# A change to a kernel

A Trainium2 kernel in raw Bass. Each change is traced through the code before it is run; then its result is given, and at the end why.

## The inputs

From the reference program:

~~~python
kernel_name = 'mk_adj_resnorm_d2_adj_r2_f394a6'
~~~

The reference program's inputs, by name, type and shape:

~~~text
x: float32 [8, 1024, 256]
adj: int32 [8, 1024, 1024]
L0_gnn_W: float32 [256, 256]
L0_gnn_b: float32 [256]
L0_gnn_attn: float32 [256, 256]
L1_gnn_attn_w: float32 [3, 512]
L1_gnn_attn_b: float32 [3]
L1_gnn_W1: float32 [3, 256, 1024]
L1_gnn_b1: float32 [3, 1024]
L1_gnn_W2: float32 [3, 1024, 256]
L1_gnn_b2: float32 [3, 256]
L1_gnn_g1: float32 [3, 256]
L1_gnn_beta1: float32 [3, 256]
L1_gnn_g2: float32 [3, 256]
L1_gnn_beta2: float32 [3, 256]
~~~

## The kernel

This version passes the check below. Parts that the changes do not touch are left out, as marked.

~~~python
from contextlib import ExitStack
import concourse.bass as bass
from concourse import mybir
P = 128
F32 = mybir.dt.float32
F32R = mybir.dt.float32r
BF16 = mybir.dt.bfloat16
I32 = mybir.dt.int32
ALU = mybir.AluOpType
ACT = mybir.ActivationFunctionType
KILO = 1024
MASKED = -1.0e30
# ... lines 13 to 15 left out
BANK = 512
MASKS = 3
G_RING = 3
P_RING = 6
LEAD = 3
VS = 3
EARLY = 6
def shapes(x, w1):
    B, N, D = x.shape
    F = w1.shape[2]
# ... lines 26 to 32 left out
    for sem, value in waits:
        eng.wait_ge(sem, value)
    eng.sem_inc(passed, 1)
def make_identity(pool, ident, done):
    pool.memset(ident[:, :], 0.0).then_inc(done, 1)
# ... lines 38 to 40 left out
class Memory:
    ALIGN = 32
    def __init__(self, nc, ctx, x, w1):
        B, N, D, _, NT, KD, _ = shapes(x, w1)
# ... lines 45 to 52 left out
        ctx.enter_context(nc.sbuf_tensor("arena", [P, (total + self.ALIGN) // 4], F32))
# ... lines 54 to 58 left out
        self.ident = self.place("ident", [P, P])
        self.A = ctx.enter_context(nc.psum_tensor("A", [P, BANK // P, BANK], F32))
        self.PT = ctx.enter_context(nc.psum_tensor("PT", [P, N], F32))
        self.Y = ctx.enter_context(nc.psum_tensor("Y", [P, BANK // P, D], F32))
# ... lines 63 to 80 left out
def first_stage(nc, ctx, mem, x, adj, W, bias, attn, aw0, x1_dram, mask_dram, w1, s_next_x):
    B, N, D, _, NT, KD, _ = shapes(x, w1)
    xr, uv = mem.x_rows, mem.uv
    stage = Stage()
    NC = N // BANK
    TC = BANK // P
# ... lines 87 to 94 left out
    def sem(name):
        return ctx.enter_context(nc.semaphore("a_" + name))
    ident = mem.ident
# ... lines 98 to 135 left out
    xo = sb("xo", [P, 2, D], F32, "rows at work")
    aw = sb("aw", [P, 2, D], F32, "rows at work")
    prod = sb("prod", [P, 2, D], F32, "rows at work")
    S = [mem.A[:, 2 * i:2 * i + 2, :].rearrange("p a n -> p (a n)") for i in range(2)]
    PT = mem.PT
    O, J = (mem.Y[:, 2 * i:2 * i + 2, :].rearrange("p a d -> p (a d)") for i in range(2))
    s_id = sem("ident")
# ... lines 143 to 173 left out
    s_z = sem("values_scaled")
# ... lines 175 to 182 left out
    s_uv = sem("uv")
# ... lines 184 to 191 left out
    def sync(sp, beside):
        def load_adj(b, k):
            sp.dma_start(adj_t[:, k % AR, :], adj[b, k * P:(k + 1) * P, :]).then_inc(s_adj[k % AR], 16)
        def load_xs(b, c):
            ts = slice(TC * c, TC * (c + 1))
            sp.dma_start(xs[:, ts, :], x[b].rearrange("(t p) d -> p t d", p=P)[:, ts, :]).then_inc(s_xs[c], 16)
# ... lines 198 to 201 left out
        def store_x1(b, k):
            sp.wait_ge(s_ln, LN * (NT * b + k + 1))
            sp.dma_start(x1_dram[b * NT + k], xo[:, k % 2, :]).then_inc(s_st[k % 2], 16)
# ... lines 205 to 251 left out
    def gpsimd(pool, beside):
# ... lines 253 to 260 left out
        def mask1_tile(b, k, start):
# ... lines 262 to 265 left out
            pool.tensor_tensor(dg, dg, ident_i[:, :], ALU.add).then_inc(s_mask, 1)
# ... lines 267 to 271 left out
        def deviation(b, k):
# ... lines 273 to 275 left out
            pool.tensor_tensor(ve[:, i:i + 1], mv[:, i, 1:2], eps[:, :], ALU.add).then_inc(s_rs, 1)
# ... lines 277 to 289 left out
    def scalar(act, beside):
# ... lines 291 to 297 left out
        def fold_hi(step, to):
            act.wait_ge(s_fold, 2 * step + 1)
            act.activation(to[0][:, :, :], mem.A[:, step, :].rearrange("p (k d) -> p k d", d=D), ACT.Copy).then_inc(s_fhi, 1)
# ... lines 301 to 355 left out
    def vector(dve, beside):
        dve.wait_ge(s_id, 2)
        dve.tensor_copy(ident_i[:, :], ident[:, :]).then_inc(s_idr, 1)
# ... lines 359 to 373 left out
        def folded_column(step, to, done):
            pair = mem.A[:, 2, 2 * KD * step:2 * KD * (step + 1)].rearrange("p (k i) -> p k i", i=2)
            dve.wait_ge(s_fold, 2 * step + 2)
            dve.tensor_copy(to[:, :], pair[:, :, 0]).then_inc(s_bias, 1)
            dve.wait_ge(s_bias, done + 1)
            dve.tensor_tensor(to[:, :], pair[:, :, 1], to[:, :], ALU.add).then_inc(s_bias, 1)
        def proj_lo(b, par, p):
# ... lines 381 to 386 left out
            elif part == 1:
                dve.scalar_tensor_tensor(yT[par][1][:, k, cs], src, shift_col[:, k:k + 1],
                                         yT[par][0][:, k, cs].bitcast(F32), ALU.add, ALU.subtract).then_inc(s_plo, 1)
# ... lines 390 to 399 left out
        def masked_scores(b, k, start):
# ... lines 401 to 407 left out
            dve.tensor_tensor_reduce(out=t[i][:, :], in0=S[i][:, :], in1=mask0[:, i, :], scale=1.0, scalar=LOWEST,
                                     op0=ALU.add, op1=ALU.max, accum_out=mx[:, i:i + 1]).then_inc(s_t, 1)
# ... lines 410 to 417 left out
        def scaled(b, k):
# ... lines 419 to 428 left out
            dve.scalar_tensor_tensor(z[:, :], out[:, 0:D], rinv[:, i:i + 1], bias_row[:, :], ALU.mult, ALU.add).then_inc(s_z, 1)
        def negative_part(b, k, start):
            n = NT * b + k
            dve.wait_ge(s_z, n + 1)
# ... lines 433 to 435 left out
        def residual_stats(b, par, k, start):
# ... lines 437 to 442 left out
            dve.wait_ge(s_z, n + 1)
            dve.scalar_tensor_tensor(y[:, i, :], z[:, :], 0.0, xr[:, par, k, :], ALU.max, ALU.add).then_inc(s_ln, 1)
            dve.wait_ge(s_ln, LN * n + 1)
            dve.wait_ge(s_ex, n + 1)
            dve.scalar_tensor_tensor(y[:, i, :], neg[:, i, :], -1.0, y[:, i, :], ALU.add, ALU.add).then_inc(s_ln, 1)
# ... lines 448 to 451 left out
        def norm(b, k, start):
# ... lines 453 to 457 left out
            if n >= 2:
                dve.wait_ge(s_uv, 2 * (n - 1))
            dve.tensor_scalar(xo[:, i, :], y[:, i, :], mv[:, i, 0:1], rstd[:, i:i + 1], ALU.subtract,
                              ALU.mult).then_inc(s_ln, 1)
        def projections(b, k):
# ... lines 463 to 466 left out
            for j in range(2):
                if n >= 1:
                    dve.wait_ge(s_uv, 2 * n - 1 + j)
                dve.scalar_tensor_tensor(prod[:, j, :], xo[:, k % 2, :], 1.0, aw[:, j, :], ALU.mult, ALU.mult,
                                         accum_out=uv[:, NC * b + k // TC, j, k % TC:k % TC + 1]).then_inc(s_uv, 1)
# ... lines 472 to 489 left out
        def emit(b, par, first, last):
            for k in range(NT):
# ... lines 492 to 496 left out
                if not last:
# ... lines 498 to 502 left out
                if not (last and k + 3 >= NT):
                    mask0_tile(b + (k + 3) // NT, (k + 3) % NT, False)
                if not (last and k + 2 >= NT):
                    masked_scores(b + (k + 2) // NT, (k + 2) % NT, False)
                if not last:
# ... lines 508 to 511 left out
                if not (last and k + 1 >= NT):
# ... lines 513 to 528 left out
    def tensor(pe, beside, line_copied):
        pe.wait_ge(s_id, 2)
        pe.wait_ge(s_w, 16)
        for k in range(KD):
            for o in range(KD):
                pe.transpose(PT[:, k * BANK + o * P:k * BANK + (o + 1) * P], w_in[:, o, k * P:(k + 1) * P],
                             ident[:, :]).then_inc(s_wt, 1)
        pe.wait_ge(s_wlo, 2)
        def fold(step, left, column, pairs):
            for k in range(KD):
                ks = slice(k * P, (k + 1) * P)
                for i in range(KD):
                    mm = split_product(pe, mem.A[:, step, k * D:(k + 1) * D], (left[0][:, i, ks], left[1][:, i, ks]),
                                       (wn[0][:, i, :], wn[1][:, i, :]), i == 0, i == KD - 1)
            mm.then_inc(s_fold, 1)
            pe.wait_ge(s_bias, 4 * step + 2)
            for k in range(KD):
                ks, at_k = slice(k * P, (k + 1) * P), 2 * (KD * step + k)
                for i in range(KD):
                    for part in range(2):
                        mm = pe.matmul(mem.A[:, 2, at_k:at_k + 2], column[part][:, i, ks], pairs[:, i, :],
                                       start=(i == 0 and part == 0), stop=(i == KD - 1 and part == 1))
            mm.then_inc(s_fold, 1)
        def project(b, par, p, start):
# ... lines 553 to 562 left out
            if part == 0:
                for q in range(TC):
                    mm = pe.transpose(out[:, q * P:(q + 1) * P], xs[:, TC * c + q, k * P:(k + 1) * P], ident[:, :])
            elif part == 1:
# ... lines 567 to 569 left out
                cs, os = slice(c * BANK, (c + 1) * BANK), slice(k * P, (k + 1) * P)
                for i in range(KD):
                    mm = split_product(pe, out[:, :], (mid[0][:, i, os], mid[1][:, i, os]),
                                       (xT[par][0][:, i, cs], xT[par][1][:, i, cs]), i == 0, i == KD - 1)
            else:
# ... lines 575 to 577 left out
                for q in range(2):
                    ts = slice((2 * g + q) * P, (2 * g + q + 1) * P)
                    for i in range(KD):
                        mm = split_product(pe, out[:, q * D:(q + 1) * D], (xT[par][0][:, i, ts], xT[par][1][:, i, ts]),
                                           (wT[0][:, i, :], wT[1][:, i, :]), i == 0, i == KD - 1)
            mm.then_inc(s_mm, 1)
        def scores(b, par, j, start):
# ... lines 585 to 589 left out
            ts = slice(j * P, (j + 1) * P)
            for c in range(NC):
                cs = slice(c * BANK, (c + 1) * BANK)
                for k in range(KD):
                    mm = split_product(pe, S[j % 2][:, cs], (yT[par][0][:, k, ts], yT[par][1][:, k, ts]),
                                       (xT[par][0][:, k, cs], xT[par][1][:, k, cs]), k == 0, k == KD - 1)
            mm.then_inc(s_s, 1)
        def transpose_probs(b, j, start):
# ... lines 598 to 600 left out
            for g in range(2):
                if not start:
                    pe.wait_ge(s_tlo, 2 * n - 1 + g)
                for q in range(TC):
                    js = slice((TC * g + q) * P, (TC * g + q + 1) * P)
                    mm = pe.transpose(PT[:, js], t[j % 2][:, js], ident[:, :])
                mm.then_inc(s_tr, 1)
        def values(b, par, k, start):
# ... lines 609 to 613 left out
            if out is J:
                pe.wait_ge(s_z, n - 1)
            elif not start:
                pe.wait_ge(s_z, n if b < B - 1 or k == 0 else n - 1)
            hi, lo = pT[k % 2]
            for j in range(NT):
                js = slice(j * P, (j + 1) * P)
                pe.matmul(out[:, 0:DE], hi[:, js], hn[par][0][:, j, :], start=(j == 0), stop=False)
                pe.matmul(out[:, 0:DE], lo[:, js], hn[par][0][:, j, :], start=False, stop=False)
                mm = pe.matmul(out[:, 0:D], hi[:, js], hn[par][1][:, j, :], start=False, stop=(j == NT - 1))
            mm.then_inc(s_pv, 1)
# ... lines 625 to 635 left out
        def emit(b, par, first, last):
            for k in range(NT):
                if not last:
                    project(b + 1, 1 - par, SLOT_OF[k][0], False)
                if not (last and k + 2 >= NT):
                    scores(b + (k + 2) // NT, par if k + 2 < NT else 1 - par, (k + 2) % NT, False)
                if not last:
                    for p in SLOT_OF[k][1:]:
                        project(b + 1, 1 - par, p, False)
                if not (last and k + 1 >= NT):
# ... lines 646 to 649 left out
    stage.sync, stage.gpsimd, stage.scalar, stage.vector, stage.tensor = sync, gpsimd, scalar, vector, tensor
    stage.tiles, stage.products, stage.quarter = B * NT, PJ, NC * KD
    stage.steps = LN
    stage.s_wt, stage.s_wlo, stage.s_mm, stage.s_plo, stage.s_s, stage.s_t = s_wt, s_wlo, s_mm, s_plo, s_s, s_t
    stage.s_tr, stage.s_tlo, stage.s_pv, stage.s_z, stage.s_ln = s_tr, s_tlo, s_pv, s_z, s_ln
    stage.s_uv, stage.s_st, stage.s_mst = s_uv, s_st, s_mst
# ... lines 656 to 658 left out
def layer_buffers(nc, ctx, mem, x, w1, s_rows):
    B, N, D, F, NT, KD, KF = shapes(x, w1)
    L = Layers()
    def sb(name, shape, dt=F32, on="always"):
        return mem.place(name, shape, dt, on)
    def sem(name):
        return ctx.enter_context(nc.semaphore(name))
    LAYERS = w1.shape[0]
    DE = D + 2
    TC = BANK // P
    L.ident = mem.ident
# ... lines 670 to 675 stand in the diff
    L.ab = sb("ab", [P, LAYERS])
    L.ub = sb("ub", [P, 2, NT])
    L.vcol = sb("vcol", [P, NT])
    L.v8 = sb("v8", [P, VS, NT])
    L.v2 = sb("v2", [P, VS, NT])
    L.top = sb("top", [P, 2, NT])
    L.z = sb("z", [P, NT])
    L.small = sb("small", [P, 2, NT])
    L.m = sb("m", [P, NT])
    L.rcol = sb("rcol", [P, 2, NT])
    L.line = sb("line", [2 * NT, P])
    L.spare = sb("spare", [P, N], BF16)
    L.mask = [sb("mask0", [P, N], BF16)]
    mem.again("spare")
    L.early = sb("early", [P, TC, D])
    L.vrow = [sb("vrow0", [P, N], F32, "raw weights")]
    L.vrow.append(sb("vrow1", [P, N], F32, "xs"))
    L.mask += [sb(f"mask{i}", [P, N], BF16, "xs") for i in (1, 2)]
    L.t = sb("t", [P, NT, BANK], F32, "xT")
    L.rrow = sb("rrow", [P, 2, 2, BANK], F32, "weights")
    later = "adjacency and odd values"
    L.x_hi = [sb("x_hi0", [P, NT, DE], F32R, "even batch"), sb("x_hi1", [P, NT, DE], F32R, later)]
    L.x_lo = [sb("x_lo0", [P, NT, D], F32R, "even batch"), sb("x_lo1", [P, NT, D], F32R, later)]
    L.maskT = sb("maskT", [P, NT, BANK], BF16, "even batch")
    L.w = [sb(f"w{f}", [P, 4, D], F32R, "even batch" if f < EARLY else later) for f in range(KF)]
    L.x1 = sb("x1", [P, TC, D], F32, later)
    L.aw = sb("aw", [P, 2, D], F32, later)
    L.b1 = sb("b1", [P, LAYERS, KF], F32, later)
    L.g1 = sb("g1", [P, LAYERS, KD], F32, later)
    L.be1 = sb("be1", [P, LAYERS, KD], F32, later)
    L.b2 = sb("b2", [P, LAYERS, KD], F32, later)
    L.shift = sb("shift", [P, LAYERS, KD], F32, later)
    L.rinv = sb("rinv", [P, TC], F32, later)
    L.st = sb("st", [P, TC, 6], F32, later)
    L.mv = sb("mv", [P, TC, 2], F32, later)
    L.ve = sb("ve", [P, TC], F32, later)
    L.rstd = sb("rstd", [P, TC], F32, later)
    L.nm = sb("nm", [P, TC], F32, later)
    L.nmr = sb("nmr", [P, TC], F32, later)
    L.st2 = sb("st2", [P, TC, 6], F32, later)
    L.mv2 = sb("mv2", [P, TC, 2], F32, later)
    L.ve2 = sb("ve2", [P, TC], F32, later)
    L.rstd2 = sb("rstd2", [P, TC], F32, later)
    L.nm2 = sb("nm2", [P, TC], F32, later)
    L.nmr2 = sb("nmr2", [P, TC], F32, later)
    L.pT = [sb("pT_hi", [P, P_RING, BANK], F32R, "odd keys"), sb("pT_lo", [P, P_RING, BANK], F32R, "odd keys")]
    L.u = sb("u", [P, TC, D], F32, "odd keys")
    L.h = sb("h", [P, KD, BANK], F32, "rows at work")
    L.h_hi = sb("h_hi", [P, KD, BANK], F32R, "rows at work")
    L.h_lo = sb("h_lo", [P, KD, BANK], F32R, "rows at work")
    L.g = sb("g", [P, 2, BANK], F32, "probabilities transposed")
# ... lines 727 to 732 stand in the diff
    L.s_consts = sem("consts")
    L.s_ones = sem("ones")
    L.s_columns = sem("columns")
    L.s_ab_in = sem("ab_in")
    L.s_shift = sem("shift")
    L.s_g2_in = sem("g2_in")
    L.s_aw_in = sem("aw_in")
    L.s_raw_in = sem("raw_in")
    L.s_raw_hi = sem("raw_hi")
    L.s_raw_lo = sem("raw_lo")
    L.s_split_out = sem("split_out")
    L.s_split_in = sem("split_in")
    L.s_x_hi = sem("x_hi")
    L.s_x_lo = sem("x_lo")
    L.s_vprep = sem("vprep")
    L.s_vlineT = sem("vlineT")
    L.s_vline = sem("vline")
    L.s_vline_out = sem("vline_out")
    L.s_vrow_in = [sem(f"vrow_in{i}") for i in range(2)]
    L.s_top = sem("top")
    L.s_cols = sem("cols")
    L.s_rlineT = sem("rlineT")
    L.s_rline = sem("rline")
    L.s_rline_out = sem("rline_out")
    L.s_rrow_in = [sem(f"rrow_in{i}") for i in range(2)]
    L.s_t = sem("t")
    L.s_tm = [sem(f"tm{i}") for i in range(4)]
    L.s_exp = sem("exp")
    L.s_lo = sem("lo")
    L.s_agg = sem("agg")
    L.s_rinv = sem("rinv")
    L.s_u = sem("u")
    L.s_st = sem("st")
    L.s_mv = sem("mv")
    L.s_rs = sem("rs")
    L.s_n1 = sem("n1")
    L.s_hT = sem("hT")
    L.s_h = sem("h")
    L.s_h_lo = sem("h_lo")
    L.s_ffn1 = sem("ffn1")
    L.s_gelu = sem("gelu")
    L.s_g_lo = sem("g_lo")
    L.s_ffn2 = sem("ffn2")
    L.s_st2 = sem("st2")
    L.s_mv2 = sem("mv2")
    L.s_rs2 = sem("rs2")
    L.s_n2 = sem("n2")
    L.s_scaled = sem("scaled")
    L.s_uv = sem("uv")
    L.s_xst = sem("xst")
    L.s_x1_in = sem("x1_in")
    L.s_fin = sem("fin")
# ... lines 785 to 791 stand in the diff
    L.s_end_line = sem("end_line")
    L.s_x_in = s_rows
    L.s_mask = [sem(f"mask_in{i}") for i in range(MASKS)]
    L.s_maskT = [sem(f"maskT_in{i}") for i in range(2)]
    L.s_maskT_out = [sem(f"maskT_out{i}") for i in range(2)]
# ... lines 797 to 803 left out
def graph_layers(nc, L, stage, x, rows, out, mask, turned, split, vline, rline, par):
    attn_w, attn_b, W1, b1, W2, b2, g1, be1, g2, be2 = par
    B, N, D, F, NT, KD, KF = shapes(x, W1)
    LAYERS = W1.shape[0]
    DE, TC = D + 2, BANK // P
    NCH = N // BANK
    C = B * NCH
    K = LAYERS * C
    NB = LAYERS * B
    HALF = NT // 2
    COLS = 7 * NCH
    SLOTS = stage.tiles
    LAST = SLOTS - NT
    V_AT = {21: 0, 31: 1, 43: 2}
    R_AT = {41: 0, 59: 1}
    SPLIT_AT = {2 + 2 * f: f for f in range(KF)}
# ... lines 820 to 826 left out
    assert NCH == 2 and NT == NCH * TC and KF == NT and KD == 2
    mask_rows = mask.rearrange("t p n -> (t p) n")
    def layer_of(k):
        return k // C
# ... lines 831 to 834 left out
    def w2_part(part, f):
        return L.w[f][:, 3 - part, :]
    def split_at(k):
        f = k % C - 4
        return [f] if layer_of(k) < LAYERS - 1 and 0 <= f < KF else []
# ... lines 840 to 846 left out
    def sync(sp):
        def load_x(n):
            if n == 1:
                sp.wait_ge(stage.s_ln, stage.steps * SLOTS)
                for i in range(2):
                    sp.wait_ge(stage.s_st[i], 16 * SLOTS // 2)
            if n >= B:
                sp.wait_ge(L.s_xst, 16 * (NCH * n + NCH - C))
# ... lines 855 to 859 left out
        def load_mask(r):
            if r >= NT * NB:
                return
            if r == 0:
                sp.wait_ge(L.s_split_out, 16 * KF)
# ... lines 865 to 905 left out
        def load_r(k):
            n, cs = k // 2, slice(k % 2 * BANK, (k % 2 + 1) * BANK)
# ... lines 908 to 918 left out
        def load_raw(layer, f):
            n = KF * layer + f
# ... lines 921 to 923 left out
        def store_split(layer, f):
            sp.wait_ge(L.s_raw_lo, KF * layer + f + 1)
            sp.dma_start(split[layer, f], (L.x1 if layer > 0 else L.early)[:, :, :]).then_inc(L.s_split_out, 16)
        def load_split(layer, f):
            if f == 0:
                sp.wait_ge(L.s_split_out, 16 * KF * (layer + 1))
            if layer > 0:
                sp.wait_ge(L.s_ffn2, KF * (C * layer - 1) + f + 1)
            elif f == 0:
                sp.wait_ge(stage.s_pv, LAST)
            elif f == EARLY:
                sp.wait_ge(stage.s_pv, SLOTS)
            sp.dma_start(L.w[f][:, :, :].bitcast(F32), split[layer, f]).then_inc(L.s_split_in, 16)
        def load_norm2(layer):
            if layer == 0:
                sp.wait_ge(stage.s_tr, 2 * SLOTS)
# ... lines 940 to 943 left out
        def load_attention(layer):
            if layer > 1:
                sp.wait_ge(L.s_uv, 2 * TC * C * (layer - 1))
            for i in range(2):
                sp.dma_start(L.aw[:, i, :], attn_w[layer, i * D:(i + 1) * D].partition_broadcast(P)).then_inc(L.s_aw_in, 16)
        def load_x1(m):
            if m == K - C:
                sp.wait_ge(L.s_split_out, 16 * KF * LAYERS)
# ... lines 952 to 954 left out
        def store(m):
            xo = L.xo[m % 2]
            if layer_of(m) == LAYERS - 1:
                sp.wait_ge(L.s_out, TC * (m - (K - C) + 1))
                sp.dma_start(out[m - (K - C)], xo[:, :, :]).then_inc(L.s_xst, 16)
            else:
                sp.wait_ge(L.s_scaled, 2 * (m + 1))
                sp.dma_start(rows[m + C], xo[:, :, :]).then_inc(L.s_xst, 16)
        def store_last():
            for pair in range(2):
                ts = slice(2 * pair, 2 * pair + 2)
                sp.wait_ge(L.s_end_out[pair], 2)
                sp.dma_start(out[C - 1][:, ts, :], L.xo[(K - 1) % 2][:, ts, :]).then_inc(L.s_xst, 16)
        def columns():
            sp.wait_ge(stage.s_pv, SLOTS)
            with nc.allow_non_contiguous_dma("columns of the layers' vectors"):
                for dst, src in ((L.b1, b1), (L.g1, g1), (L.be1, be1), (L.b2, b2)):
                    for layer in range(LAYERS):
                        sp.dma_start(dst[:, layer, :], src[layer].rearrange("(k p) -> p k", p=P)).then_inc(L.s_columns, 16)
        def beside(slot):
# ... lines 975 to 1010 left out
            if slot == SLOTS + NT - 2:
                load_maskT(1, 1)
        def rest():
            for i in range(2):
                sp.wait_ge(stage.s_mst[i], 16 * SLOTS // 2)
# ... lines 1016 to 1023 left out
        def follow():
            for k in range(K + 2):
# ... lines 1026 to 1041 left out
                arriving = layer_of(k) if k < K and new_layer(k) else 0
# ... lines 1043 to 1045 left out
                if k >= 2 and layer_of(k - 2) < LAYERS - 1:
# ... lines 1047 to 1053 left out
                for f in split_at(k):
                    store_split(layer_of(k) + 1, f)
                if arriving:
                    for f in range(3, KF - 3):
# ... lines 1058 to 1062 left out
                if arriving:
                    load_split(arriving, KF - 3)
                    load_split(arriving, KF - 2)
                for r in tops[2:]:
                    load_mask(r + MASKS)
                if arriving:
                    load_split(arriving, KF - 1)
# ... lines 1070 to 1073 left out
                if 2 <= k <= K and layer_of(k - 2) == LAYERS - 1:
# ... lines 1075 to 1077 left out
                if 2 <= k <= K and new_layer(k - 1):
                    load_norm2(layer_of(k - 1))
                    if layer_of(k - 1) + 1 < LAYERS:
                        load_attention(layer_of(k - 1) + 1)
            sp.wait_ge(L.s_xst, 16 * (K + 1))
        return beside, rest
    def gpsimd(pool):
# ... lines 1085 to 1087 left out
        def v_prepare(n):
            slot = NCH * n % C
            both = L.uv[:, slot:slot + NCH, :, :]
            if n >= B:
                pool.wait_ge(L.s_uv, 2 * TC * (NCH * n + NCH - C))
            if n >= 1:
                pool.wait_ge(L.s_vlineT, n)
            if n < 3:
                pool.wait_ge(stage.s_uv, 2 * NT * (n + 1))
# ... lines 1097 to 1101 left out
            pool.tensor_scalar(L.ub[:, n % 2, :].rearrange("p (c t) -> p c t", c=NCH), both[:, :, 0, :],
                               L.ab[:, n // B:n // B + 1], None, ALU.add).then_inc(L.s_vprep, 1)
# ... lines 1104 to 1109 left out
        def row_columns(n, part):
            done = COLS * n + COLS // NCH * part
            cs = slice(TC * part, TC * (part + 1))
# ... lines 1113 to 1115 left out
            pool.tensor_tensor(L.z[:, cs], L.ub[:, n % 2, cs], L.top[:, n % 2, cs], ALU.add).then_inc(L.s_cols, 1)
# ... lines 1117 to 1120 left out
            pool.tensor_scalar(L.small[:, 0, cs], L.small[:, 0, cs], SLOPE, None, ALU.add).then_inc(L.s_cols, 1)
# ... lines 1122 to 1128 left out
        def deviation1(k):
# ... lines 1130 to 1132 left out
            pool.tensor_tensor(L.ve[:, :], L.mv[:, :, 1], L.eps[:, :], ALU.add).then_inc(L.s_rs, 1)
# ... lines 1134 to 1138 left out
        def deviation2(m):
            if m >= 1:
                pool.wait_ge(L.s_n2, TC * m)
            pool.wait_ge(L.s_mv2, TC * (m + 1))
            pool.tensor_tensor(L.ve2[:, :], L.mv2[:, :, 1], L.eps[:, :], ALU.add).then_inc(L.s_rs2, 1)
# ... lines 1144 to 1148 left out
        def deviation3(i):
            pool.wait_ge(L.s_fin_mv, TC * (i + 1))
            pool.tensor_tensor(L.ve2[:, :], L.mv2[:, :, 1], L.eps[:, :], ALU.add).then_inc(L.s_fin_rs, 1)
            pool.wait_ge(L.s_fin_rs, 2 * i + 1)
            pool.tensor_tensor(L.rstd2[:, :], L.ve2[:, :], L.half[:, :], ALU.pow).then_inc(L.s_fin_rs, 1)
        def end_deviation(pair, norm):
            ts = slice(2 * pair, 2 * pair + 2)
            step = 4 * pair + 2 * norm
            pool.wait_ge(L.s_end, 1 + 12 * pair + (4 if norm == 0 else 12))
            pool.tensor_tensor(L.ve2[:, ts], L.mv2[:, ts, 1], L.eps[:, ts], ALU.add).then_inc(L.s_end_rs, 1)
            pool.wait_ge(L.s_end_rs, step + 1)
            pool.tensor_tensor(L.rstd2[:, ts], L.ve2[:, ts], L.half[:, ts], ALU.pow).then_inc(L.s_end_rs, 1)
            if norm == 1 and pair == 0:
                pool.tensor_tensor(L.nm2[:, ts], L.mv2[:, ts, 0], L.minus[:, ts], ALU.mult).then_inc(L.s_end_line, 1)
                pool.wait_ge(L.s_end_rs, step + 2)
                pool.wait_ge(L.s_end_line, 1)
                pool.tensor_tensor(L.nmr2[:, ts], L.nm2[:, ts], L.rstd2[:, ts], ALU.mult).then_inc(L.s_end_line, 1)
        def add_masks(k, groups):
            for g in groups:
                pool.wait_ge(L.s_t, NT * k + 2 * g + 2)
                pool.wait_ge(L.s_maskT[g // 2], 16 * (k + 1))
                pool.dma_start(L.t[:, 2 * g:2 * g + 2, :], L.maskT[:, 2 * g:2 * g + 2, :], accum_op=ALU.add).then_inc(L.s_tm[g], 16)
# ... lines 1171 to 1199 left out
        def rest():
            add_masks(1, range(2, 4))
            deviation1(0)
            pool.wait_ge(stage.s_pv, SLOTS)
            pool.wait_ge(stage.s_t, SLOTS)
            for i in range(2):
                pool.wait_ge(stage.s_mst[i], 16 * SLOTS // 2)
# ... lines 1207 to 1225 left out
            for pair, norm in ((0, 0), (0, 1), (1, 0), (1, 1)):
                end_deviation(pair, norm)
        return beside, rest
    def scalar(act):
# ... lines 1230 to 1249 left out
        def exps(k, j):
# ... lines 1251 to 1253 left out
            if n == 0:
                act.wait_ge(stage.s_s, SLOTS)
# ... lines 1256 to 1259 left out
        def h(m, i):
            layer = layer_of(m)
            act.wait_ge(L.s_hT, KD * m + i + 1)
            if m == 0 and i == 0:
                act.wait_ge(L.s_shift, 1)
                act.wait_ge(stage.s_uv, 2 * SLOTS)
                for j in range(2):
# ... lines 1267 to 1272 stand in the diff
        def n1(k, t):
            if t == 0:
                act.wait_ge(L.s_rs, 4 * (k + 1))
            act.activation(L.u[:, t, :], L.u[:, t, :], ACT.Identity, bias=L.nmr[:, t:t + 1],
                           scale=L.rstd[:, t:t + 1]).then_inc(L.s_n1, 1)
# ... lines 1278 to 1285 stand in the diff
        def end_norm():
            xo = L.xo[(K - 1) % 2]
            act.wait_ge(L.s_end_line, 2)
            for t in range(2):
                act.activation(xo[:, t, :], xo[:, t, :], ACT.Identity, bias=L.nmr2[:, t:t + 1],
                               scale=L.rstd2[:, t:t + 1]).then_inc(L.s_end_out[0], 1)
        def gelu(m, f):
            n = KF * m + f
            bias = L.b1[:, layer_of(m), f:f + 1]
            act.wait_ge(L.s_ffn1, n + 1)
            if n == 0:
                act.wait_ge(stage.s_pv, SLOTS)
            if n >= 2:
                act.wait_ge(L.s_g_lo, n - 1)
            act.activation(L.g[:, n % 2, :], L.G[f % 2][:, :], ACT.Gelu, bias=bias).then_inc(L.s_gelu, 1)
            if n >= G_RING:
                act.wait_ge(L.s_ffn2, n - G_RING + 1)
            act.activation(L.g_hi[:, n % G_RING, :], L.G[f % 2][:, :], ACT.Gelu, bias=bias).then_inc(L.s_gelu, 1)
        def raw_hi(layer, f):
            n = KF * layer + f
# ... lines 1306 to 1308 left out
        def beside(slot):
# ... lines 1310 to 1322 left out
            if slot == SLOTS:
                exps(0, 4)
                exps(0, 5)
        def rest():
            for j in range(6, NT):
                exps(0, j)
            for j in range(LEAD):
                exps(1, j)
            for k in range(1, K + 2):
                ffn = k <= K
                for j in range(LEAD, NT):
# ... lines 1334 to 1345 left out
                for f in range(KF):
# ... lines 1347 to 1360 left out
                    if f == 1 and k < K:
                        for i in split_at(k):
                            raw_hi(layer_of(k) + 1, i)
                if k + 1 < K:
                    for j in range(LEAD):
                        exps(k + 1, j)
        return beside, rest
    def vector(dve):
        def row_top(r):
# ... lines 1370 to 1376 left out
            dve.tensor_tensor_reduce(out=L.spare[:, :], in0=L.vrow[VROW_AT[n]][:, :], in1=L.mask[MASK_AT[r]][:, :], scale=1.0, scalar=LOWEST,
                                     op0=ALU.add, op1=ALU.max, accum_out=L.top[:, n % 2, s:s + 1]).then_inc(L.s_top, 1)
        def score(k, j):
# ... lines 1380 to 1385 left out
            dve.scalar_tensor_tensor(L.t[:, j, :], L.rrow[:, 0, k % 2, :], L.v8[:, k // 2 % VS, j:j + 1], L.rrow[:, 1, k % 2, :],
                                     ALU.add, ALU.max).then_inc(L.s_t, 1)
# ... lines 1388 to 1392 left out
        def sums(k):
# ... lines 1394 to 1401 left out
            for t in range(TC):
                dve.scalar_tensor_tensor(L.u[:, t, :], L.A[:, t, 0:D], L.rinv[:, t:t + 1], L.x[:, k // 2 % 2, TC * (k % 2) + t, :],
                                         ALU.mult, ALU.add).then_inc(L.s_u, 1)
        def stats1(k):
            n = TC * k
            for t in range(TC):
                dve.wait_ge(L.s_u, n + t + 1)
                dve.bn_stats(L.st[:, t, :], L.u[:, t, :]).then_inc(L.s_st, 1)
            if k >= 1:
                dve.wait_ge(L.s_rs, 4 * k)
# ... lines 1412 to 1422 stand in the diff
                dve.bn_aggr(L.mv2[:, t, :], L.st2[:, t, :]).then_inc(L.s_mv2, 1)
        def scaled(m, step):
            xo = L.xo[m % 2]
            if step == 0:
                dve.wait_ge(L.s_n2, TC * (m + 1))
                if new_layer(m):
                    dve.wait_ge(L.s_g2_in, 32 * (layer_of(m) + 1))
                dve.tensor_tensor(xo[:, :, :], xo[:, :, :], L.g2[:, :].unsqueeze(1).to_broadcast([P, TC, D]),
# ... lines 1431 to 1433 left out
            dve.tensor_tensor(xo[:, :, :], xo[:, :, :], L.be2[:, :].unsqueeze(1).to_broadcast([P, TC, D]),
                              ALU.add).then_inc(L.s_scaled, 1)
        def projections(m, tiles):
            slot = m % C
            xo = L.xo[m % 2]
            if 0 in tiles:
                dve.wait_ge(L.s_scaled, 2 * (m + 1))
                if new_layer(m):
                    dve.wait_ge(L.s_aw_in, 32 * (layer_of(m) + 1))
            for t in tiles:
                for i in range(2):
                    n = 2 * (TC * m + t) + i
                    if n >= 2:
                        dve.wait_ge(L.s_uv, n - 1)
                    dve.scalar_tensor_tensor(L.prod[:, i, :], xo[:, t, :], 1.0, L.aw[:, i, :], ALU.mult, ALU.mult,
                                             accum_out=L.uv[:, slot, i, t:t + 1]).then_inc(L.s_uv, 1)
# ... lines 1450 to 1455 left out
        def h_lo(m):
            for i in range(KD):
                dve.wait_ge(L.s_h, 2 * (KD * m + i + 1))
                dve.scalar_tensor_tensor(L.h_lo[:, i, :], L.h[:, i, :], L.b2[:, layer_of(m), i:i + 1], L.h_hi[:, i, :].bitcast(F32),
                                         ALU.subtract, ALU.subtract).then_inc(L.s_h_lo, 1)
        def g_lo(m, f):
            n = KF * m + f
            dve.wait_ge(L.s_gelu, 2 * (n + 1))
            dve.tensor_tensor(L.g_lo[:, n % G_RING, :], L.g[:, n % 2, :], L.g_hi[:, n % G_RING, :].bitcast(F32),
                              ALU.subtract).then_inc(L.s_g_lo, 1)
        def final_sum(m):
            i = m - (K - C)
            xo = L.xo[m % 2]
            dve.wait_ge(L.s_x1_in, 16 * (i + 1))
            dve.wait_ge(L.s_scaled, 2 * (m + 1))
            dve.tensor_tensor(xo[:, :, :], xo[:, :, :], L.x1[:, :, :], ALU.add).then_inc(L.s_fin, 1)
        def final_stats(m):
            i = m - (K - C)
            xo = L.xo[m % 2]
            n = TC * i
            dve.wait_ge(L.s_fin, i + 1)
            for t in range(TC):
                dve.bn_stats(L.st2[:, t, :], xo[:, t, :]).then_inc(L.s_st2, 1)
# ... lines 1479 to 1481 left out
        def final_norm(m):
            i = m - (K - C)
            xo = L.xo[m % 2]
            dve.wait_ge(L.s_fin_rs, 2 * (i + 1))
            for t in range(TC):
                dve.tensor_scalar(xo[:, t, :], xo[:, t, :], L.mv2[:, t, 0:1], L.rstd2[:, t:t + 1], ALU.subtract,
                                  ALU.mult).then_inc(L.s_out, 1)
        def end_sum():
            dve.wait_ge(L.s_x1_in, 16 * C)
            dve.tensor_tensor(L.x1[:, :, :], L.x1[:, :, :], L.be2[:, :].unsqueeze(1).to_broadcast([P, TC, D]),
                              ALU.add).then_inc(L.s_end, 1)
        def end(pair):
# ... lines 1494 to 1500 stand in the diff
                dve.wait_ge(L.s_end, done + 1 + i)
# ... lines 1502 to 1509 stand in the diff
                dve.wait_ge(L.s_end, done + 5 + i)
                if i == 0:
                    dve.wait_ge(L.s_end_rs, 4 * pair + 2)
                dve.scalar_tensor_tensor(xo[:, t, :], xo[:, t, :], L.rstd2[:, t:t + 1], L.x1[:, t, :], ALU.mult,
                                         ALU.add).then_inc(L.s_end, 1)
            for i, t in enumerate(tiles):
                dve.wait_ge(L.s_end, done + 7 + i)
                dve.bn_stats(L.st2[:, t, :], xo[:, t, :]).then_inc(L.s_end, 1)
# ... lines 1518 to 1520 left out
            if pair == 0:
                return
            dve.wait_ge(L.s_end_rs, 8)
            for t in tiles:
                dve.tensor_scalar(xo[:, t, :], xo[:, t, :], L.mv2[:, t, 0:1], L.rstd2[:, t:t + 1], ALU.subtract,
                                  ALU.mult).then_inc(L.s_end_out[1], 1)
        def raw_lo(layer, f):
            to = L.x1 if layer > 0 else L.early
            dve.wait_ge(L.s_raw_hi, KF * layer + f + 1)
            dve.tensor_tensor(to[:, 0:4:2, :].bitcast(F32R), to[:, 0:4:2, :], to[:, 1:4:2, :],
                              ALU.subtract).then_inc(L.s_raw_lo, 1)
        def shifts():
            dve.wait_ge(L.s_columns, 16 * 4 * LAYERS)
            dve.tensor_tensor(L.shift[:, :, :], L.be1[:, :, :], L.b2[:, :, :], ALU.add).then_inc(L.s_shift, 1)
        def beside(slot):
# ... lines 1536 to 1552 left out
            if slot == SLOTS:
                p_lo(0, 3)
            if slot == SLOTS + 1:
                p_lo(0, 4)
            if slot == SLOTS + 2:
                p_lo(0, 5)
            if slot == SLOTS + 3:
# ... lines 1560 to 1562 left out
            if slot == SLOTS + 4:
# ... lines 1564 to 1566 left out
            if slot == SLOTS + 5:
                score(1, 6)
                score(1, 7)
        def rest():
            p_lo(1, 0)
            sums(0)
            p_lo(1, 1)
            stats1(0)
            p_lo(1, 2)
            for k in range(1, K + 1):
                old = 2 <= k <= K
# ... lines 1578 to 1590 stand in the diff
                        row_top(r)
                if agg:
                    p_lo(k, NT - 1)
                if k == 1:
                    shifts()
# ... lines 1596 to 1604 left out
                for f in range(KF):
                    if ffn:
                        g_lo(k - 1, f)
# ... lines 1608 to 1614 left out
                    if f in (2, 3) and old:
# ... lines 1616 to 1620 left out
                    if old and not projected:
# ... lines 1622 to 1630 left out
                    if f == 3 and agg:
                        for i in split_at(k):
                            raw_lo(layer_of(k) + 1, i)
                if after:
                    p_lo(k + 1, 0)
                if old and not projected:
                    final_norm(k - 2)
                if after:
                    p_lo(k + 1, 1)
                for r in tops[3:4]:
# ... lines 1641 to 1646 stand in the diff
    def tensor(pe):
        def v_line(n, dst):
            pe.wait_ge(L.s_vprep, 4 * n + 1)
            pe.transpose(dst, L.vcol[:, :], L.ident[:, :]).then_inc(L.s_vlineT, 1)
        def r_line(n, dst):
            pe.wait_ge(L.s_cols, COLS * (n + 1))
            pe.transpose(dst, L.rcol[:, :, :].rearrange("p a s -> p (a s)"), L.ident[:, :]).then_inc(L.s_rlineT, 1)
# ... lines 1654 to 1658 left out
        def transpose_n1(m):
            pe.wait_ge(L.s_n1, TC * (m + 1))
            if m == 0:
                pe.wait_ge(stage.s_tlo, 2 * SLOTS)
            else:
                pe.wait_ge(L.s_gelu, 2 * KF * m)
            for i in range(KD):
                for t in range(TC):
                    mm = pe.transpose(L.G[i][:, t * P:(t + 1) * P], L.u[:, t, i * P:(i + 1) * P], L.ident[:, :])
                mm.then_inc(L.s_hT, 1)
        def aggregate(k):
            par = k // 2 % 2
            if k == 0:
                pe.wait_ge(stage.s_t, SLOTS)
            else:
                pe.wait_ge(L.s_u, TC * k)
            if k >= 2:
                pe.wait_ge(L.s_vline, min((k + 4) // 2 + 1, NB))
# ... lines 1677 to 1682 stand in the diff
                    ts = slice(t * P, (t + 1) * P)
                    hi, lo = L.pT[0][:, n % P_RING, ts], L.pT[1][:, n % P_RING, ts]
                    pe.matmul(L.A[:, t, 0:DE], hi, L.x_hi[par][:, j, :], start=(j == 0), stop=False)
# ... lines 1686 to 1700 stand in the diff
                pe.wait_ge(L.s_gelu, 2 * (n - 1))
            if f == 1:
                pe.wait_ge(L.s_h, 2 * KD * (m + 1))
            if new_layer(m) and f == 0:
                pe.wait_ge(L.s_split_in, 16 * KF * (layer_of(m) + 1))
            for i in range(KD):
# ... lines 1707 to 1709 left out
                pe.matmul(L.G[f % 2][:, :], w1_part(1, f, i), L.h_hi[:, i, :], start=False, stop=False)
                if f == 0:
                    pe.wait_ge(L.s_h_lo, KD * m + i + 1)
                mm = pe.matmul(L.G[f % 2][:, :], w1_part(0, f, i), L.h_lo[:, i, :], start=False, stop=(i == KD - 1))
# ... lines 1714 to 1731 stand in the diff
            if slot in V_AT:
                v_line(V_AT[slot], L.lines[0:NT, 0:P])
            if slot in R_AT:
                r_line(R_AT[slot], L.lines[0:2 * NT, 0:P])
        def rest():
            aggregate(0)
            aggregate(1)
            for k in range(1, K + 1):
                if k < K:
                    transpose_n1(k - 1)
# ... lines 1742 to 1749 stand in the diff
                    if f == 1 and k < K:
                        pe.wait_ge(L.s_u, TC * (k + 1))
                        for n in v_made(k):
                            v_line(n, L.A[0:NT, 2, 0:P])
                    if f == 2:
                        for n in r_made(k):
                            r_line(n, L.A[0:2 * NT, 0, 0:P])
# ... lines 1757 to 1762 stand in the diff
    return engines
def program(nc, x, adj, L0_W, L0_b, L0_attn, attn_w, attn_b, W1, b1, W2, b2, g1, beta1, g2, beta2, out):
    B, N, D, _, NT, _, _ = shapes(x, W1)
    TC = BANK // P
    C = B * N // BANK
    layers = W1.shape[0]
    rows = nc.dram_tensor("rows", (layers * C * TC, P, D), F32, kind="Internal").ap()
# ... lines 1770 to 1777 left out
    with ExitStack() as ctx:
        mem = Memory(nc, ctx, x, W1)
        s_rows = ctx.enter_context(nc.semaphore("x_in"))
        stage = first_stage(nc, ctx, mem, x, adj, L0_W, L0_b, L0_attn, attn_w[0], rows, mask, W1, s_rows)
        mem.restart()
        L = layer_buffers(nc, ctx, mem, x, W1, s_rows)
# ... lines 1784 to 1828 left out
~~~

## The check

Each version is built for the chip and then run in the instruction-level simulator with its race detector on. The run must end, and the outputs must be finite and agree with the reference within bounds. A version can fail by a data race, a semaphore race, a deadlock, NaN or inf, wrong values, a read of memory that it has not written, or a refusal by the build. The simulator fills memory that was never written with NaN and refuses most reads of bytes that still belong to an earlier tile. The race detector takes semaphore waits and drains, with what follows from them, as order. Queue order serves between TensorE's matmuls and transposes, except in the row-tile case below; on another engine it does not order a compute instruction's write after an earlier compute instruction's read, whatever the distance. It also counts as data races, when nothing orders them, two engines on one PSUM bank and 32-partition quadrant, reads included; two matmuls from different row tiles of one tiling mode into one bank and quadrant; and two Pool instructions in which different Q7 cores both read or both write the same 16 partitions, the cores being counted from each operand's start partition. A wait on an engine's compute instruction covers its earlier compute instructions. Most reads of SBUF or PSUM bytes last written under another tensor's name are refused, padding included.

## Change 1, to the kernel above

~~~diff
--- before.py
+++ after.py
@@ -670,6 +670,7 @@
     L.uv = mem.uv
     L.x = mem.x_rows
     L.A, L.G, L.Y, L.lines = mem.A, mem.G, mem.Y, mem.PT
+    L.YT = [mem.Y[:, 2 * i:2 * i + 2, :].rearrange("p a d -> p (a d)") for i in range(2)]
     L.half = sb("half", [P, TC])
     L.minus = sb("minus", [P, TC])
     L.eps = sb("eps", [P, TC])
@@ -727,6 +728,7 @@
     L.g_hi = sb("g_hi", [P, G_RING, BANK], F32R, "probabilities transposed")
     L.g_lo = sb("g_lo", [P, G_RING, BANK], F32R, "probabilities transposed")
     L.xo = [sb("xo0", [P, TC, D], F32, "probabilities"), sb("xo1", [P, TC, D], F32, "odd keys")]
+    L.zT = [xo[:, :, :].rearrange("p (i a) d -> p i (a d)", i=KD) for xo in L.xo]
     L.prod = sb("prod", [P, 2, D], F32, "probabilities")
     L.g2 = sb("g2", [P, D], F32, "probabilities")
     L.be2 = sb("be2", [P, D], F32, "probabilities")
@@ -785,7 +787,8 @@
     L.s_fin_mv = sem("fin_mv")
     L.s_fin_rs = sem("fin_rs")
     L.s_out = sem("out")
-    L.s_last_bank = sem("last_bank")
+    L.s_zT = sem("zT")
+    L.s_zT_turned = sem("zT_turned")
     L.s_end = sem("end_step")
     L.s_end_rs = sem("end_rs")
     L.s_end_out = [sem(f"end_out{i}") for i in range(2)]
@@ -1267,6 +1270,7 @@
                     act.wait_ge(stage.s_st[j], 16 * SLOTS // 2)
             if m >= 1:
                 act.wait_ge(L.s_ffn1, KF * m)
+                act.wait_ge(L.s_zT, KD * m)
             for dst, shift in ((L.h_hi, L.be1), (L.h, L.shift)):
                 act.activation(dst[:, i, :], L.G[i][:, :], ACT.Identity, bias=shift[:, layer, i:i + 1],
                                scale=L.g1[:, layer, i:i + 1]).then_inc(L.s_h, 1)
@@ -1278,8 +1282,6 @@
         def n2(m):
             xo = L.xo[m % 2]
             act.wait_ge(L.s_rs2, 4 * (m + 1))
-            if m >= 2:
-                act.wait_ge(L.s_xst, 16 * (m - 1))
             for t in range(TC):
                 act.activation(xo[:, t, :], L.Y[:, t, :], ACT.Identity, bias=L.nmr2[:, t:t + 1],
                                scale=L.rstd2[:, t:t + 1]).then_inc(L.s_n2, 1)
@@ -1412,11 +1414,19 @@
             for t in range(TC):
                 dve.wait_ge(L.s_st, n + t + 1)
                 dve.bn_aggr(L.mv[:, t, :], L.st[:, t, :]).then_inc(L.s_mv, 1)
+        def sum_z(m):
+            dve.wait_ge(L.s_ffn2, KF * (m + 1))
+            if m >= 2:
+                dve.wait_ge(L.s_xst, 16 * (m - 1))
+                if layer_of(m - 2) < LAYERS - 1:
+                    dve.wait_ge(L.s_uv, 2 * TC * (m - 1))
+            for i in range(KD):
+                dve.tensor_tensor(L.zT[m % 2][:, i, :], L.YT[i][:, :], L.h[:, i, :], ALU.add).then_inc(L.s_zT, 1)
         def stats2(m):
             n = TC * m
             for t in range(TC):
-                if t == 0:
-                    dve.wait_ge(L.s_ffn2, KF * (m + 1))
+                if t % 2 == 0:
+                    dve.wait_ge(L.s_zT_turned, 2 * m + t // 2 + 1)
                 dve.bn_stats(L.st2[:, t, :], L.Y[:, t, :]).then_inc(L.s_st2, 1)
             for t in range(TC):
                 dve.wait_ge(L.s_st2, n + TC * max(0, m - (K - C)) + t + 1)
@@ -1494,7 +1504,7 @@
             xo = L.xo[(K - 1) % 2]
             tiles = (2 * pair, 2 * pair + 1)
             done = 1 + 12 * pair
-            dve.wait_ge(L.s_last_bank, pair + 1)
+            dve.wait_ge(L.s_zT_turned, 2 * (K - 1) + pair + 1)
             for t in tiles:
                 dve.bn_stats(L.st2[:, t, :], L.Y[:, t, :]).then_inc(L.s_end, 1)
             for i, t in enumerate(tiles):
@@ -1502,8 +1512,6 @@
                 dve.bn_aggr(L.mv2[:, t, :], L.st2[:, t, :]).then_inc(L.s_end, 1)
             dve.wait_ge(L.s_end, done + 4)
             for t in tiles:
-                if t == 0:
-                    dve.wait_ge(L.s_xst, 16 * (K - 2))
                 dve.scalar_tensor_tensor(xo[:, t, :], L.Y[:, t, :], L.mv2[:, t, 0:1], L.g2[:, :], ALU.subtract,
                                          ALU.mult).then_inc(L.s_end, 1)
             for i, t in enumerate(tiles):
@@ -1578,13 +1586,15 @@
                 agg, ffn, after = k < K, k <= K, k + 1 < K
                 projected = old and layer_of(k - 2) < LAYERS - 1
                 tops = tops_of(k)
+                if old:
+                    sum_z(k - 2)
                 if agg:
-                    for j in range(LEAD, LEAD + 2):
+                    for j in range(LEAD, LEAD + 3):
                         p_lo(k, j)
                 if old:
                     stats2(k - 2)
                 if agg:
-                    for j in range(LEAD + 2, NT - 1):
+                    for j in range(LEAD + 3, NT - 1):
                         p_lo(k, j)
                 if k > 1:
                     for r in tops[:1]:
@@ -1641,6 +1651,7 @@
                     row_top(r)
                 if after:
                     p_lo(k + 1, 2)
+            sum_z(K - 1)
             for pair in range(2):
                 end(pair)
         return beside, rest
@@ -1677,6 +1688,8 @@
                 pe.wait_ge(L.s_rline, min((k - 1) // 2 + 2, NB))
             pe.wait_ge(L.s_x_lo, 4 * (k // 2 + 1))
             for j in range(NT):
+                if k >= 2 and j == 2:
+                    transpose_z(k - 2)
                 n = NT * k + j
                 pe.wait_ge(L.s_lo, n + 1)
                 for t in range(TC):
@@ -1686,15 +1699,13 @@
                     pe.matmul(L.A[:, t, 0:DE], lo, L.x_hi[par][:, j, :], start=False, stop=False)
                     mm = pe.matmul(L.A[:, t, 0:D], hi, L.x_lo[par][:, j, :], start=False, stop=(j == NT - 1))
                 mm.then_inc(L.s_agg, 1)
-        def residual(m):
-            if m == 0:
-                pe.wait_ge(stage.s_z, SLOTS)
-            else:
-                pe.wait_ge(L.s_n2, TC * m)
+        def transpose_z(m):
+            pe.wait_ge(L.s_zT, KD * (m + 1))
             for t in range(TC):
                 for i in range(KD):
-                    pe.matmul(L.Y[:, t, i * P:(i + 1) * P], L.h[:, i, t * P:(t + 1) * P], L.ident[:, :],
-                              start=(t % 2 == 0 and i == 0), stop=False, is_transpose=True)
+                    mm = pe.transpose(L.Y[:, t, i * P:(i + 1) * P], L.zT[m % 2][:, i, t * P:(t + 1) * P], L.ident[:, :])
+                if t % 2 == 1:
+                    mm.then_inc(L.s_zT_turned, 1)
         def up(m, f):
             n = KF * m + f
             if f >= 2:
@@ -1714,18 +1725,22 @@
             mm.then_inc(L.s_ffn1, 1)
         def down(m, f):
             n = KF * m + f
+            if f == 0:
+                if m == 0:
+                    pe.wait_ge(stage.s_z, SLOTS)
+                else:
+                    pe.wait_ge(L.s_n2, TC * m)
+            hi, lo = L.g_hi[:, n % G_RING, :], L.g_lo[:, n % G_RING, :]
+            pe.wait_ge(L.s_gelu, 2 * (n + 1))
+            for i in range(KD):
+                ds = slice(i * P, (i + 1) * P)
+                pe.matmul(L.YT[i][:, :], w2_part(0, f)[:, ds], hi, start=(f == 0), stop=False)
+                pe.matmul(L.YT[i][:, :], w2_part(1, f)[:, ds], hi, start=False, stop=False)
             pe.wait_ge(L.s_g_lo, n + 1)
-            last = f == KF - 1
-            for t in range(TC):
-                ts = slice(t * P, (t + 1) * P)
-                hi, lo = L.g_hi[:, n % G_RING, ts], L.g_lo[:, n % G_RING, ts]
-                pe.matmul(L.Y[:, t, :], hi, w2_part(0, f), start=False, stop=False)
-                pe.matmul(L.Y[:, t, :], hi, w2_part(1, f), start=False, stop=False)
-                mm = pe.matmul(L.Y[:, t, :], lo, w2_part(0, f), start=False, stop=last and t % 2 == 1)
-                if m == K - 1 and last and t % 2 == 1:
-                    mm.then_inc(L.s_last_bank, 1)
-            if not (m == K - 1 and last):
-                mm.then_inc(L.s_ffn2, 1)
+            for i in range(KD):
+                ds = slice(i * P, (i + 1) * P)
+                mm = pe.matmul(L.YT[i][:, :], w2_part(0, f)[:, ds], lo, start=False, stop=(f == KF - 1))
+            mm.then_inc(L.s_ffn2, 1)
         def beside(slot):
             if slot in V_AT or slot in R_AT:
                 pe.wait_ge(stage.s_tlo, 2 * (slot + 2))
@@ -1742,8 +1757,9 @@
                 if 1 < k < K:
                     aggregate(k)
                 up(k - 1, 0)
+                if k == K:
+                    transpose_z(K - 2)
                 up(k - 1, 1)
-                residual(k - 1)
                 for f in range(KF):
                     if f + 2 < KF:
                         up(k - 1, f + 2)
@@ -1757,6 +1773,7 @@
                     if k == K - 1 and f == KF - 1:
                         transpose_n1(K - 1)
                     down(k - 1, f)
+            transpose_z(K - 1)
         return beside, line_copied, rest
     engines = Engines()
     engines.sync, engines.gpsimd, engines.scalar, engines.vector, engines.tensor = sync, gpsimd, scalar, vector, tensor
~~~

### Trace

**Step 1. Hunks in order.**
- `L.YT`: two 512-column views of `Y`, one 2 KiB PSUM bank each.
- `L.zT`: views of `xo0`/`xo1` as `p i (a d)`, with i=2 and a=2.
- Semaphores: `s_last_bank` goes; `s_zT` and `s_zT_turned` arrive.
- `h(m)`: gains a wait `s_zT >= KD*m`.
- `n2(m)`: loses its `s_xst` wait.
- `sum_z(m)`: new on Vector. It reads `YT[i]` and `L.h` and writes `zT[m%2]`.
- `stats2`: waits on `s_zT_turned` instead of `s_ffn2`.
- `end`: its first wait becomes `s_zT_turned`; its `s_xst` wait goes.
- Vector `rest`: `sum_z(k-2)` comes first, `p_lo` is split 3+2 instead of 2+3, and `sum_z(K-1)` precedes `end`.
- `aggregate`: calls `transpose_z(k-2)` at j==2.
- `residual` is replaced by `transpose_z`.
- `down`: produces feature-major output in `YT`; `s_ffn2` now increments for every f.
- PE `rest`: `transpose_z(K-2)` after `up(K-1, 0)`, and `transpose_z(K-1)` at the end.

**Step 2. Arithmetic of the new `down`.** The asserts give KD=2, NCH=2, TC=4, KF=8, so D=256. `w2_part(0, f)[:, ds]` is [128,128] stationary and `hi` is [128,512] moving. The output `YT[i]` is [128,512] fp32, exactly one bank. `start=(f == 0)` occurs once per bank, on that bank's first matmul, and the two banks are different zero regions. The terms are w_hi·hi, w_lo·hi and w_hi·lo, the same three as before. `hi` is read after `s_gelu >= 2*(n+1)` and `lo` after `s_g_lo >= n+1`. The residual used to be accumulated by transposes; `sum_z` now adds `L.h`, which is already feature-major with the same token order and holds the shift with b2. The values agree.

**Step 3. Operands of `sum_z`.** One PSUM input (`YT[i]`) and one SBUF input (`L.h`), with an fp32 output to SBUF. The Trainium skill's PSUM page allows a Vector instruction at most one PSUM tensor input, and that holds here. `transpose_z` reads SBUF fp32 with the fp32 `ident`, and each output lies within a bank.

**Step 4. Reuse of Y within a middle chunk (m=2, k=4).** `sum_z(2)` waits `s_ffn2 >= 24`, so all `down(2, ·)` writes are done. `transpose_z(2)` waits `s_zT >= 6`, so both Vector reads of Y are done before PE overwrites it. `stats2(2)` at t=0 waits `s_zT_turned >= 5`, when bank 0 is complete and PE may be in bank 1: different banks. At t=2 it waits 6. `n2(2)` follows `s_rs2 >= 12`, hence all of stats2 and both halves of the turning, before it overwrites `xo[0]`. `down(3, 0)` waits `s_n2 >= 12`, so the Scalar reads of Y are done. This path is ordered.

**Step 5. Does `sum_z(m)` overwrite an `xo` still in use?** For m>=2 it waits `s_xst >= 16*(m-1)`, the store of m-2. In non-final layers it also waits `s_uv >= 2*TC*(m-1)`, the last projection of m-2, which matters because reader and writer share the Vector queue. In the last layer the store itself waited on `s_out`. The wait removed from `n2` therefore reappears earlier. For m=0 and 1, `s_ffn2` comes after `s_g_lo`, which covers earlier Vector work, and after `stage.s_z`; PE's own first-stage reads lie earlier on its queue. The full arena placement is left out.

**Step 6. Overwriting `L.h`.** `h(m)` waits `s_zT >= 2*m`, so `sum_z(m-1)` has read it. Could that make a cycle? `sum_z(m-1)` needs `down(m-1, 7)`, hence the last gelu of m-1. `h(m)` needs `s_hT` from `transpose_n1(m)`, which already waits `s_gelu >= 16*m`. Every needed gelu precedes `h(m)`, so there is no cycle from this wait.

**Step 7. The wait inside `aggregate`.** At k, j=0 and 1 need `p_lo(k, 0)` and `p_lo(k, 1)`, issued at the end of Vector iteration k-1. `sum_z(k-2)` leads iteration k and does not need `aggregate(k)`. `stats2(k-2)` now follows `p_lo(k, 5)`. If Scalar issued `n2(k-2)` between `exps(k, 4)` and `exps(k, 5)`, that would be circular. The placing lines (1334 to 1345) are left out, so nothing is concluded from them. At k=K, `transpose_z(K-2)` follows `up(K-1, 0)` and precedes `down(K-1, 0)`, where `s_n2` is awaited; the order is sound.

**Step 8. The tail: which bytes does each half of the turning read?** `zT` has i=0 at xo tiles 0 and 1 (elements 0..511) and i=1 at tiles 2 and 3. The transpose for t reads `zT[:, i, t*P:(t+1)*P]`:
- t=0,1: elements 0..255 (tile 0) and 512..767 (tile 2).
- t=2,3: elements 256..511 (tile **1**) and 768..1023 (tile 3).

The first increment of `s_zT_turned` comes after t=1, when tile 1 has not yet been read by PE.

**Step 9. What does `end(0)` write?** `dve.wait_ge(L.s_zT_turned, 2 * (K - 1) + pair + 1)` with pair=0 needs only 2K-1, the increment after t=1. Next come two `bn_stats`, two `bn_aggr` and `dve.wait_ge(L.s_end, done + 4)`, all on Vector's own semaphore. Then `scalar_tensor_tensor(xo[:, t, :], L.Y[:, t, :], ...)` runs for t=0 and t=1. The t=1 write covers elements 256..511 of `xo[(K-1)%2]`, exactly what the PE transposes for t=2 and t=3 with i=0 read.

Does anything else order these? The first `s_end_rs` wait in `end(0)` stands after this write, and Pool's deviation for it depends on `s_end`, not on PE. The wait for value 2K is in `end(1)`, later. The lines of `end(0)` up to the write are all printed. PE's t=2,3 transposes therefore have no edge to the Vector write.

**Step 10. Why the ordinary path escapes this.** In `n2` the overwrite of xo comes after statistics of all four tiles, so after both increments. The half-wise release was right for the Y banks (and for the old xo, which PE did not read). With xo now holding the transposed source, it releases too early. For `end(1)`, value 2K covers every transpose.

**Step 11. Weighing.** Bank use, arithmetic and the middle of the loop hold on the printed lines. The hidden position of `n2` leaves a small deadlock risk. The unordered pair in the tail, a PE read of xo tile 1 against the Vector write of it in `end(0)`, is present on every schedule for a detector that takes only waits and drains as order, even if timing would usually keep the values right. The forecast is a data race in SBUF.

Verdict before the run: it fails with a data race (chance of passing: 5 in 100).

### Result

The version deadlocked.

~~~text
DeadlockException: Deadlock detected!
simulate(): machine quiescent with 67 timeline(s) still parked — deadlock:
  core 0 I-10529: parked on SemWait { wait: SyncWait { sync_type: semaphore, id: 197, ant_name: Some("rs2"), wait_mode: sem_ge_imm, wait_value: Some(188), wait_reg: None }, receive_overhead_ns: 8 }
  core 0 I-19975: parked on SemWait { wait: SyncWait { sync_type: semaphore, id: 208, ant_name: Some("zT_turned"), wait_mode: sem_ge_imm, wait_value: Some(93), wait_reg: None }, receive_overhead_ns: 7 }
[cut]
~~~

## Trying a fix

With `rs2` read as `4 * (m + 1)`, 188 gives m=46, so Scalar is parked in `n2(46)`. `zT_turned` 93 is `2 * m + t // 2 + 1` with m=46 and t=0, so Vector is parked in `stats2(46)`. `end` would need an odd K, whereas NCH=2 makes K even. The rest of the message is cut. At K=48, PE runs `up(47, 0)` before `transpose_z(46)`. That `up` waits for `s_h_lo`, and Vector likely issues `h_lo(47)` in left-out lines after `stats2(46)`: a cycle. The added call after `up(k - 1, 0)` set it off; before k=K, `aggregate` turns first. The turning must precede `up`, whatever the left-out order. Steps 8 and 9 found a second slip: `end(0)` writes xo tile 1 before the turning's second half reads it. That write must wait for `2 * K`.

~~~diff
--- before.py
+++ after.py
@@ -1512,4 +1512,5 @@
                 dve.bn_aggr(L.mv2[:, t, :], L.st2[:, t, :]).then_inc(L.s_end, 1)
             dve.wait_ge(L.s_end, done + 4)
+            dve.wait_ge(L.s_zT_turned, 2 * K)
             for t in tiles:
                 dve.scalar_tensor_tensor(xo[:, t, :], L.Y[:, t, :], L.mv2[:, t, 0:1], L.g2[:, :], ALU.subtract,
@@ -1757,7 +1758,7 @@
                 if 1 < k < K:
                     aggregate(k)
-                up(k - 1, 0)
                 if k == K:
                     transpose_z(K - 2)
+                up(k - 1, 0)
                 up(k - 1, 1)
                 for f in range(KF):
~~~

`transpose_z(46)` then needs only `sum_z(46)`, which leads Vector's last iteration and depends on `down(46, 7)` and a store already due, so the cycle opens. In the tail the wait for `2 * K` puts the xo writes after all transposes, and PE needs nothing from `end` to reach that count. No memory or semaphore is added. The remaining risk lies in arena placements left out, since `sum_z` writes xo earlier than `n2` did. Chance of passing: 84 in 100.

The patched version passed the check.

The pass confirms that the cycle is gone; nothing ran on a chip. The move changes PE's real queue order, and the added wait adds real order. No run tested the `end` wait alone or showed its race. That wait holds back the tile 0 write too, although only the first half of the turning reads tile 0. The place of `h_lo(47)` was only "likely" in the try.

## Why change 1 failed

The place of `h_lo(47)` follows from printed lines: it needs `h(47)`, which waits `s_zT >= 94`, so it stands after `sum_z(46)`, and at k=K `agg` is false, so `stats2(46)` comes next. Before the change `stats2` waited only for `down(46, 7)`, queued ahead of `up(47, 0)`. A chip would hang too: the Trainium skill's page on debugging hangs names an unsatisfiable set of semaphore waits as a cause.

The trace in hindsight. Step 7 went wrong: "At k=K, `transpose_z(K-2)` follows `up(K-1, 0)` and precedes `down(K-1, 0)`, where `s_n2` is awaited; the order is sound." It checked only the later consumer and never listed the waits inside `up(47, 0)`. Step 6 cleared `h(m)` against gelu and did not use the fact that its new wait places `h_lo(47)` after `sum_z(46)`.

Step 1 counted the split with `p_lo(k, NT-1)` included. With LEAD=3 and NT=8, the two loops alone go from 2+2 to 3+1.

The race of steps 8 to 10 is sound by the code: `end(0)` may write xo tile 1 while PE still has to transpose it. The deadlock comes first, so no run showed it. The patched version does not have it, because `end` waits for `2 * K` before it writes xo. Step 11 ranked it first because the earlier cycle was missed.

To carry over. When a block that another engine now waits for is queued behind other work on its own engine, list every wait inside that work and check that none depends, directly or through a third engine, on what the waiting engine issues after its wait. Check this for each trip whose code order differs, here the last one.
